# One message-passing graph layer: edge MLP, destination sums, normalised node update

A Trainium2 kernel in raw Bass, and a series of changes to it. Each change is traced through the code, then its result is given.

The edges are handled as 208 pairs of tile groups, up to 1024 edges each, over four buffer slots. In PE step s, `summing` adds the finished messages of pair s-2 into a PSUM window, `pre` computes the first layer (of pair s+1 once the six raw pairs are past), and `window` projects the destination nodes of pair s+3. The pool engine gathers source rows by indirect DMA, the sync engine loads edges and windows, the scalar engine applies Relu and copies windows into `rhs`, and the vector engine builds one-hot masks, adds gathered rows and accumulates sums into a ring. Node chunks are updated and normalised, and a general path handles edge lists that do not fit the windows. Counting semaphores such as `pe_steps`, `rhs_made`, `hsum_made` and `added` order the engines.

## The inputs

The reference program's inputs, by name, type and shape:

~~~text
x: float32 [12500, 64]
src: int32 [212500]
dst: int32 [212500]
edge_attr_32: float32 [212500, 32]
L0_gnn_mW1: float32 [160, 128]
L0_gnn_mb1: float32 [128]
L0_gnn_mW2: float32 [128, 64]
L0_gnn_mb2: float32 [64]
L0_gnn_uW1: float32 [128, 128]
L0_gnn_ub1: float32 [128]
L0_gnn_uW2: float32 [128, 64]
L0_gnn_ub2: float32 [64]
~~~

## The kernel

This version passes the check below. Parts that the changes do not touch are left out, as marked.

~~~python
from contextlib import ExitStack
from itertools import count as count_up
import concourse.bass as bass
from concourse import mybir
F32 = mybir.dt.float32
I32 = mybir.dt.int32
U8 = mybir.dt.uint8
ALU = mybir.AluOpType
ACT = mybir.ActivationFunctionType
AX_X = mybir.AxisListType.X
P = 128
N, E = 12500, 212500
D, DE, H = 64, 32, 128
EPS = 1e-5
TILES = 4
GE = TILES * P
PT = 2 * TILES
PW = PT * P
NG = -(-E // GE)
PAIRS = -(-E // PW)
SLOTS = 4
ITERS = PAIRS // SLOTS
LAST_PAIR = PAIRS - 1
LAST_COUNT = E - LAST_PAIR * PW
TAIL = LAST_COUNT - GE
ET = -(-E // P)
WIN = P - DE
WMAX = N - WIN
NC = 256
NP = NC // 2
CHUNKS = N // NC
LAST = (N - CHUNKS * NC) // 2
LAG = 6
ENDS = CHUNKS + 1 - (ITERS - LAG)
TURN = 8
RING = TURN * NC
DEG = 96
BLOCKS = CHUNKS + 1
PLACE_MAX = N - 1 + CHUNKS * NC
XZ = (BLOCKS - 1) * 2 * NC + 2 * NC + N - CHUNKS * NC
HIGH = (1 << 14) - NC
NEAR_END = PAIRS - 3
XC = PT * P
XN = N // XC
XLAST = (N - XN * XC) // 4
XL = 2
TABLE = [(q, P if q < XN else XLAST) for q in range(XN + 1)]
RAW = 6
FIRST = RAW + 1
PREP = 3
TWOS = 10
DFIRST = 6 * SLOTS
SI, SR = LAST_PAIR // 3, 3
ZEROS_ACT = (1, 3)
ZEROS_DVE = (0, 2, 4, 5, 6)
Q_FITS = 7
Q_WEIGHTS = 8
Q_DST = 4
Q_PAIRS = 8
X_AFTER = {0: 3, 1: 4, 3: 5, 5: 6}
ONES = 100
UPD, Y, SQUARES, SCALE, STORE, PUT = 0, 1, 2, 3, 4, 5
STAGES = ((UPD,), (Y,), (SQUARES,), (SCALE, PUT))
EARLY = 16
COL_FROM = 11
COL_EVERY = 2
COL_TILE = PT - 1
COL_ACT = 60
COL_LOADS = (12, 16, 12, 12, 8)
COL_DVE = 32
COL_GROUP = 6
DVE_FROM = COL_ACT
assert sum(COL_LOADS) == COL_ACT and all(n % 4 == 0 for n in COL_LOADS)
WORD = 4
COL_MADE = 6
BASE = 16512 + NC * WORD
TAB = (PAIRS + 2) // 2
LAST_ROWS = TILES - 1
LAST_TILES = ((LAST_ROWS, P), (TILES, TAIL))
GR = H + 1
SUM_ROWS = -(-(N + P) // P) * P
# ... lines 82 to 87 left out
def gnn_kernel(nc, x, xT, srcT, dst, dstT, edgeT, mW1, mb1, mW2T, mb2, uW1, ub1, uW2, ub2, out):
    table_src = nc.dram_tensor("table_src", (N, H), F32, kind="Internal").ap()
    table_dst = nc.dram_tensor("table_dst", (N, H), F32, kind="Internal").ap()
    sums_d = nc.dram_tensor("sums_d", (SUM_ROWS, GR), F32, kind="Internal").ap()
    with ExitStack() as ctx:
        def sb(name, shape, dt=F32):
            return ctx.enter_context(nc.sbuf_tensor(name, shape, dt))
        def pb(name, shape):
            return ctx.enter_context(nc.psum_tensor(name, shape, F32))
        def sem(name):
            return ctx.enter_context(nc.semaphore(name))
# ... lines 99 to 106 left out
        ring_i = both_i[DE:DE + 1, :]
        idx_all = sb("idx_all", [P, PAIRS * PT], I32)
        raw_x = sb("raw_x", [P, RAW - SLOTS, PT, D])
        gath = sb("gath", [P, SLOTS, PW])
        onehot = sb("onehot", [P, SLOTS, PT * WIN])
        lhs = sb("lhs", [P, SLOTS, PW])
        rhs = sb("rhs", [P, SLOTS, H])
        xwin = sb("xwin", [D + 1, SLOTS, WIN])
        hid = sb("hid", [P, SLOTS, PW])
        deg = sb("deg", [P, SLOTS])
        place = sb("place", [P, PAIRS])
        lane = sb("lane", [P, 1])
        col_f = sb("col_f", [P, 2 * TAB])
        col_tab = sb("col_tab", [P, 2, P], I32)
        col_x = sb("col_x", [D, SLOTS, P])
        root = sb("root", [P, 1])
        ident = sb("ident", [P, P])
        iota = sb("iota", [P, WIN])
        ones = sb("ones", [P, P])
# ... lines 126 to 268 left out
        block = ctx.enter_context(nc.Block())
        def after(eng, s, value):
            if not isinstance(value, int) or value > 0:
                eng.wait_ge(s, value)
        def let(eng):
            eng.sem_inc(passed, 1)
        def cols(start, count):
            return slice(start, start + count) if isinstance(start, int) else bass.ds(start, count)
        def spot(n):
            return n + n // NC * NC + NC
        def chunk(c, count):
            return cols(c * 2 * NC + NC, count)
        def sums_of(c, count):
            return cols(c * 2 * NC, count)
        def pair(it, k, back=0):
            it, k = it + (k - back) // SLOTS, (k - back) % SLOTS
            p = it * SLOTS + k
            return None if isinstance(p, int) and not 0 <= p < PAIRS else (p, it, k)
        def is_last(p):
            return isinstance(p, int) and p == LAST_PAIR
        def hot(k, j, m):
            return onehot[0:m, k, j * WIN:(j + 1) * WIN]
        def win(p, k):
            at = 2 * P + (p // 2 * P if isinstance(p, int) and p < PREP else 0)
            return ps_sum[(k + 1) % 2][0:WIN, at:at + P]
        def parts(p):
            return ((0, TILES, P), (TILES, 1, TAIL)) if is_last(p) else ((0, PT, P),)
        def tiles_of(p):
            return [(first + j, m) for first, t, m in parts(p) for j in range(t)]
        def rows_of(p):
            return LAST_ROWS if is_last(p) else PT
        def count_of(p):
            return LAST_COUNT if is_last(p) else PW
        def steps_for_pre(p):
            return 0 if isinstance(p, int) and p < 0 else p + 2 if is_raw(p) else p
        def steps_for_sum(p):
            return 0 if isinstance(p, int) and p < 0 else p + 3
        def steps_for_window(p):
            return p - 2
# ... lines 308 to 314 left out
            def end(i, stage):
                c = ITERS - LAG + i
                node(c, stage, NP if c < CHUNKS else LAST, i)
# ... lines 318 to 340 left out
        def is_raw(p):
            return isinstance(p, int) and p < RAW
        def raw(r, j):
            return hid[:, r, j * D:(j + 1) * D] if r < SLOTS else raw_x[:, r - SLOTS, j, :]
        def has_cols(p):
            return COL_FROM <= p < PAIRS and (p - COL_FROM) % COL_EVERY == 0
        def col_tile(p):
            return LAST_ROWS if is_last(p) else COL_TILE
        def gathers_of(p):
            return rows_of(p) if is_last(p) else PT - has_cols(p)
        def got(p):
            return 16 * sum(gathers_of(q) for q in range(RAW, p + 1) if q % SLOTS == p % SLOTS)
        def col_batches(p):
            return sum(has_cols(q) for q in range(COL_FROM, p + 1))
        def col_before(p):
            return next((q for q in range(p - SLOTS, COL_FROM - 1, -SLOTS) if has_cols(q)), None)
        def first_cols(p):
            return has_cols(p) and col_before(p) is None
        def zeroed_before(p):
            return sum(first_cols(q) for q in range(p + 1))
        def two_of(p):
            return 16 * len([q for q in range(TWOS, p + 1, 2) if q // 2 % 2 == p // 2 % 2])
        def edges_here(eng, p, it, k):
            eng.wait_ge(edge_in[k], it * 16 + 16) if p < TWOS else eng.wait_ge(edge_two_in[k // 2], two_of(p))
        def dst_here(eng, p, it, k):
            eng.wait_ge(dst_b_in[k], it * 16 + 16) if p < TWOS else eng.wait_ge(dst_two_in[k // 2], two_of(p))
        col_regs = count_up()
        def load_regs(eng, p, start, count):
            row, half = p % TAB, p // TAB
            regs = [eng.alloc_register(f"col{next(col_regs)}") for n in range(count)]
            for n in range(0, count, 32):
                eng.load(regs[n:n + 32], col_tab[row:row + 1, half, start + n:start + min(n + 32, count)])
            return regs
        def column(eng, reg):
            at = eng.snap(reg, donate=True, min_val=BASE, max_val=BASE + PLACE_MAX * WORD, out_of_modulus=WORD)
            return xz[0:D, NC:XZ].bitcast(U8)[:, bass.ds(at - BASE, WORD)].bitcast(F32)
        def copy_batch(eng, copy, k, start, regs):
            for n in range(0, len(regs), COL_GROUP):
                of = [column(eng, reg) for reg in regs[n:n + COL_GROUP]]
                for col in of:
                    eng.lower_ap(col)
                for j, col in enumerate(of):
                    ins = copy(col_x[:, k, start + n + j:start + n + j + 1], col)
            return ins
        def two_columns(eng, first, second):
            def wide(reg, start):
                low = BASE - (NC - start) * WORD
                at = eng.snap(reg, donate=True, min_val=low, max_val=low + PLACE_MAX * WORD, out_of_modulus=WORD)
                return xz[0:D, start:XZ].bitcast(U8)[:, bass.ds(at - low, (NC + 1) * WORD)].bitcast(I32)[:, ::NC]
            return wide(first, NC), wide(second, 0)
# ... lines 391 to 394 left out
                    for col in two:
                        nc.vector.lower_ap(col)
                for j, (first, second) in enumerate(of):
                    at = start + n + 2 * j
                    ins = nc.vector.tensor_tensor(to[:, at:at + 2].bitcast(I32), first, second, ALU.bitwise_or)
            return ins
        def wait_cols(eng, p):
            if p == COL_FROM:
                eng.wait_ge(cols_tabled, 6)
            if col_before(p) is not None:
                eng.wait_ge(pe_steps, steps_for_pre(col_before(p)))
            let(eng)
        def src_by_tile(p, j, m):
            return bass.IndirectOffsetOnAxis(ap=idx_all[0:m, p * PT + j:p * PT + j + 1], axis=0)
        HALVES = (slice(0, DFIRST * PT), slice(DFIRST * PT, NG * TILES))
        def free(c, slot):
            return c - slot if isinstance(c, int) else c
        def all_nodes(eng, node, looped=True):
            for c in range(1 if looped else CHUNKS):
                for k in range(UPD, STORE + 1):
                    node(c, k, NP)
# ... lines 416 to 419 left out
            for k in range(UPD, STORE + 1):
                node(CHUNKS, k, LAST)
        def tiles(eng, tile):
            tile(0, P)
            with eng.Fori(1, ET - 1) as t:
                tile(t, P)
            tile(ET - 1, E - (ET - 1) * P)
        def blocks(eng, part):
            part(0, P)
            with eng.Fori(1, N // P) as b:
                part(b, P)
            part(N // P, N % P)
        def stored(eng, phase):
            for k in range(SLOTS):
                eng.wait_ge(rows_stored[phase][k], 16 * sum(q % SLOTS == k for q, _ in TABLE))
        def blocks_of(i):
            return slice(i * XL * XC // NC, min((i + 1) * XL * XC // NC, BLOCKS))
# ... lines 437 to 454 left out
        def _(sp):
            def load_dst(half):
                at = HALVES[half]
                sp.dma_start(dst_i[:, at], dstT[:, at]).then_inc(dst_in[half], 16)
            def load_pair(p, it, k):
                count = count_of(p)
                after(sp, pe_steps, steps_for_pre(p - SLOTS))
                sp.dma_start(lhs[WIN:P, k, 0:count], edgeT[:, cols(p * PW, count)]).then_inc(edge_in[k], 16)
                here = dst[cols(p * PW, count)].rearrange("(a n) -> a n", a=1)
                sp.dma_start(dst_t[0:WIN, k, 0:count], here.broadcast_to([WIN, count])).then_inc(dst_b_in[k], 16)
            def load_two(p, it, k):
                count = count_of(p) + count_of(p + 1)
                sp.wait_ge(pe_steps, steps_for_pre(p + 1 - SLOTS))
                to = lhs[WIN:P, k:k + 2, :].rearrange("p s n -> p (s n)")[:, 0:count]
                sp.dma_start(to, edgeT[:, cols(p * PW, count)]).then_inc(edge_two_in[k // 2], 16)
                here = dst[cols(p * PW, count)].rearrange("(a n) -> a n", a=1)
                to = dst_t[0:WIN, k:k + 2, :].rearrange("p s n -> p (s n)")[:, 0:count]
                sp.dma_start(to, here.broadcast_to([WIN, count])).then_inc(dst_two_in[k // 2], 16)
            win_regs = []
            def load_window(p, it, k):
# ... lines 475 to 517 left out
            def step(it, k):
                if isinstance(it, int) and (it, k) == (0, 1):
                    load_dst(1)
                if (it, k) == (0, 2):
                    sp.dma_start(idx_all[:, EARLY * PT:], srcT[:, EARLY * PT:PAIRS * PT]).then_inc(idx_last_in, 16)
                if pair(it, k, -SLOTS):
                    load_window(*pair(it, k, -SLOTS))
                later = pair(it, k, -PREP)
                if later and later[0] < TWOS:
                    load_pair(*later)
                elif later and later[0] % 2 == 0:
                    load_two(*later)
# ... lines 530 to 534 left out
            with sp.Else():
                for p in range(PREP):
                    sp.wait_ge(edge_in[p], 16)
                    sp.wait_ge(dst_b_in[p], 16)
                    sp.wait_ge(win_in[p], 16)
                sp.wait_ge(win_in[PREP], 16)
                sp.wait_ge(idx_rest_in, 16)
                sp.wait_ge(onehot_made, 2)
                sp.wait_ge(lhs_made, 2)
                sp.dma_start(mb1b, mb1.broadcast_to([P, H])).then_inc(mb1_in, 16)
                sp.wait_ge(g_zero, 1)
                sp.dma_start(sums_d.rearrange("(r p) g -> p r g", p=P),
                             g_new.rearrange("p (a g) -> p a g", a=1).broadcast_to([P, SUM_ROWS // P, GR])).then_inc(g_cleared, 16)
                def load(t, m):
                    if isinstance(t, int) and t == 0:
                        sp.wait_ge(idx_first_in, 16)
                        for r in range(RAW):
                            sp.wait_ge(raw_got[r], 16 * PT)
                    after(sp, g_put, t * 16)
                    let(sp)
# ... lines 555 to 559 left out
                def back(b, m):
                    after(sp, g_turn, b)
                    sp.dma_start(g_old[0:m, :], sums_d[cols(b * P, m), :]).then_inc(g_back, 16)
# ... lines 563 to 565 left out
        def _(pool):
            def then(n, ins):
                ins.then_inc(consts, 1)
                pool.wait_ge(consts, n)
# ... lines 570 to 578 left out
            then(7, nc.gpsimd.memset(eps[:, :], EPS))
            then(8, nc.gpsimd.memset(xwin[D:D + 1, :, :], 1.0))
            then(9, nc.gpsimd.iota(lane[:, :], [[0, 1]], base=0, channel_multiplier=1,
                                   allow_small_or_imprecise_dtypes=True))
            then(10, nc.gpsimd.iota(upper[:, :], [[NC // SLOTS, PAIRS]], base=NC * (TURN - LAG) - WIN - NC * (SLOTS - 1) // SLOTS,
                                   channel_multiplier=0, allow_small_or_imprecise_dtypes=True))
            then(11, nc.gpsimd.memset(bound[:, NEAR_END:PAIRS], float(NC * CHUNKS)))
            pool.wait_ge(idx_first_in, 16)
            for r in range(RAW):
                if r > 0:
                    pool.wait_ge(raw_got[r - 1], 16 * PT)
                for j in range(PT):
                    pool.indirect_dma_start(raw(r, j), None, x, src_by_tile(r, j, P)).then_inc(raw_got[r], 16)
            pool.wait_ge(fits_ready, 1)
            fit = pool.value_load(fits[0:1, 0:1], min_val=0, max_val=1)
            stored(pool, 0)
            def step(it, k):
                p, it, k = pair(it, k)
                if is_raw(p):
                    return
                if p > RAW:
                    pool.wait_ge(gathered[(k - 1) % SLOTS], got(p - 1))
                tiles = tiles_of(p)[0:gathers_of(p)]
                for n, (j, m) in enumerate(tiles):
                    if n == 1 and p + 1 == EARLY:
                        pool.wait_ge(idx_last_in, 16)
                    if n == len(tiles) - 1 and RAW + SLOTS <= p + 1 < PAIRS:
                        pool.wait_ge(hsum_made, p + 1 - SLOTS + 1)
                    pool.indirect_dma_start(gath[0:m, k, j * H:(j + 1) * H], None, table_src, src_by_tile(p, j, m)).then_inc(gathered[k], 16)
            with pool.If(fit == 1):
                pool.wait_ge(idx_rest_in, 16)
                pairs(pool, step, lambda *chunk: None, lambda i: None)
            with pool.Else():
                stored(pool, 1)
                pool.wait_ge(lhs_made, 2)
                for p in range(PREP):
                    pool.wait_ge(edge_in[p], 16)
# ... lines 616 to 623 left out
                def tile(t, m):
# ... lines 625 to 633 left out
                    let(pool)
                    pool.indirect_dma_start(sums_d, bass.IndirectOffsetOnAxis(ap=g_iout[0:m, :], axis=0),
                                            g_new[0:m, :], None).then_inc(g_put, 16)
                tiles(pool, tile)
        @block.tensor
        def _(pe):
            pe.wait_ge(weights_in, 16)
            def window(p, it, k):
                pe.wait_ge(win_in[k], it * 16 + 16)
                pe.wait_ge(edge_w_in, 16)
                if not (isinstance(p, int) and p < PREP):
                    pe.wait_ge(rhs_made, p - 1)
                return nc.tensor.matmul(win(p, k), xwin[:, k, :], w_dst[:, :], start=True, stop=True)
            def turn_raw(p):
                pe.wait_ge(raw_got[p], 16 * PT)
                after(pe, hid_made, p - 1)
                for j in range(PT):
                    mm = nc.tensor.transpose(ps_pre[p % 2][0:D, j * P:(j + 1) * P], raw(p, j), ident[:, :])
                mm.then_inc(raw_turned, 1)
            zeroed = {i: (xdeg_zero_act, n + 1) for n, i in enumerate(ZEROS_ACT)}
            zeroed |= {i: (xdeg_zero_dve, n + 2) for n, i in enumerate(ZEROS_DVE)}
            def make_rows(phase, q, m):
                kk, w = ((P, w_src), (D, w_dst))[phase]
                pe.wait_ge(x_in[q // XL], 16)
                pe.wait_ge(*zeroed[q // XL])
                after(pe, rows_out[phase], q - 1)
                for j in range(PT if m == P else 4):
# ... lines 661 to 664 left out
            for q, m in TABLE:
# ... lines 666 to 675 left out
                if q == Q_WEIGHTS:
                    pe.wait_ge(node_w_in, 16 * 7)
                    nc.tensor.matmul(ps_node[:, 0:H], mw2t[:, :], uw1b[:, :], start=True, stop=True)
                    nc.tensor.matmul(ps_node[0:DEG + 1, H:2 * H], mb2c[:, :], uw1b[:, :], start=True, stop=True).then_inc(node_w, 1)
            pe.wait_ge(fits_ready, 1)
            fit = pe.value_load(fits[0:1, 0:1], min_val=0, max_val=1)
            def pre(p, it, k):
                to = ps_pre[k % 2]
                pe.wait_ge(lhs_made, p + 1)
                edges_here(pe, p, it, k)
                pe.wait_ge(rhs_made, p + 1)
                if is_raw(p):
                    pe.wait_ge(raw_copied, p + 1)
                    pe.wait_ge(raw_zero, 1)
                    for j in range(PT):
                        nc.tensor.matmul(to[:, j * H:(j + 1) * H], lhs[:, k, j * P:(j + 1) * P], rhs[:, k, :], start=True, stop=False)
                        mm = nc.tensor.matmul(to[:, j * H:(j + 1) * H], raw_t[:, j * P:(j + 1) * P], w_src[:, :], start=False, stop=True)
                    mm.then_inc(raw_pre, 1)
                    return
                pe.wait_ge(hsum_made, p - 1)
                for j, m in tiles_of(p):
                    by_cols = has_cols(p) and (j == col_tile(p) or j == TILES and is_last(p))
# ... lines 698 to 706 left out
            def summing(p, it, k):
                bank = ps_sum[k % 2]
                pe.wait_ge(hid_made, p + 1)
                if is_last(p):
                    pe.wait_ge(last_made, len(LAST_TILES))
                pe.wait_ge(onehot_made, p + 1)
                after(pe, added, 2 * (p - 1))
                pe.wait_ge(rhs_made, min(p + SLOTS, PAIRS) if isinstance(p, int) else p + SLOTS)
                for j, m in tiles_of(p):
                    nc.tensor.matmul(bank[:, 0:WIN], hid[0:m, k, j * H:(j + 1) * H], hot(k, j, m),
                                     start=(j == 0), stop=(m == TAIL or j == PT - 1))
                return nc.tensor.matmul(bank[:, P:P + WIN], deg[0:WIN, k:k + 1].broadcast_to([WIN, P]), ident[0:WIN, 0:WIN],
                                        start=True, stop=True)
            def step(it, k):
                before = pair(it, k, 1)
                if it * SLOTS + k == COL_MADE + 1:
                    pe.wait_ge(cols_listed, 2)
                    for half in range(2):
                        ins = nc.tensor.transpose(ps_node[0:TAB, half * P:(half + 1) * P], col_f[:, half * TAB:(half + 1) * TAB], ident[:, :])
                    ins.then_inc(cols_turned, 1)
                if before and is_raw(before[0]) and before[0] > 0:
                    turn_raw(before[0])
                if pair(it, k, 2):
                    done = summing(*pair(it, k, 2))
                if before and is_raw(before[0]):
                    pre(*before)
                if pair(it, k, -1) and not is_raw(pair(it, k, -1)[0]):
                    done = pre(*pair(it, k, -1))
                if pair(it, k, -PREP):
                    done = window(*pair(it, k, -PREP))
                done.then_inc(pe_steps, 1)
            def tail(i):
                if i in (0, 2):
                    summing(*pair(ITERS, 0, 2 - i // 2)).then_inc(pe_steps, 1)
            def node(c, k, m, i=0, general=False):
                bank = ps_ends[i]
                if k == UPD:
                    if general:
                        pe.wait_ge(g_copied, 2 * (N // P + 1))
                    else:
                        done = {CHUNKS - 1: NEAR_END, CHUNKS: PAIRS}[c] if isinstance(c, int) and c >= CHUNKS - 1 else (c + (LAG - 1)) * SLOTS
                        pe.wait_ge(added, 2 * done)
                        if i:
                            pe.wait_ge(hsum_made, PAIRS - 1)
                    after(pe, yout_made, free(c, i))
                    if isinstance(c, int) or not general:
# ... lines 753 to 761 left out
                    nc.tensor.matmul(bank[:, 0:2 * m], w_x[DEG:DEG + 1, :], degs, start=False, stop=False)
                    nc.tensor.matmul(bank[:, 0:2 * m], w_x[0:D, :], xz[0:D, at], start=False, stop=True).then_inc(upd_pre, 1)
                if k == Y:
                    if c == 0:
# ... lines 766 to 774 left out
            with pe.If(fit == 1):
                pe.wait_ge(rows_out[0], len(TABLE))
                turn_raw(0)
                pe.wait_ge(w_dst_in, 32)
# ... lines 779 to 782 left out
            with pe.Else():
                pe.wait_ge(rows_out[0], len(TABLE))
                pe.wait_ge(w_dst_in, 32)
                for q, m in TABLE:
                    make_rows(1, q, m)
                def tile(t, m):
                    pe.wait_ge(g_e_in, t * 16 + 16)
                    pe.wait_ge(g_col, t + 1)
                    nc.tensor.matmul(ps_pre[0][0:m, 0:H], g_e[:, 0:m], g_w, start=True, stop=True)
                    nc.tensor.transpose(ps_turn[0][0:m, 0:m], g_col_b[0:m, 0:m], ident[0:m, 0:m]).then_inc(g_mm, 1)
                    pe.wait_ge(g_ready, t + 1)
                    nc.tensor.matmul(ps_sum[0][0:m, 0:GR], g_same[0:m, 0:m], g_h[0:m, :], start=True, stop=True).then_inc(g_comb, 1)
                tiles(pe, tile)
                def part(b, m):
                    pe.wait_ge(g_back, b * 16 + 16)
                    after(pe, g_copied, 2 * b)
                    nc.tensor.transpose(ps_turn[0][:, 0:m], g_old[0:m, 0:H], ident[0:m, 0:m])
                    nc.tensor.transpose(ps_turn[1][0:DEG + 1, 0:m], g_old[0:m, GR - DEG - 1:GR], ident[0:m, 0:m]).then_inc(g_turn, 1)
                blocks(pe, part)
                all_nodes(pe, lambda c, k, m: node(c, k, m, 0, True), looped=False)
        @block.scalar
        def _(act):
# ... lines 805 to 807 left out
            def zeros(i):
                to = xz_by[D:P, blocks_of(i), NC:2 * NC]
                of = ones[D:P, 0:1].rearrange("p (a b) -> p a b", a=1).broadcast_to([P - D, to.shape[1], NC])
                nc.scalar.activation(to, of, ACT.Copy, scale=0.0).then_inc(xdeg_zero_act, 1)
# ... lines 812 to 820 left out
            def copy_raw(p):
                act.wait_ge(raw_turned, p + 1)
                after(act, raw_pre, p)
                nc.scalar.copy(raw_t[0:D, :], ps_pre[p % 2][0:D, :]).then_inc(raw_copied, 1)
            def copy_window(p, it, k):
                act.wait_ge(first_wins, 1) if isinstance(p, int) and p < PREP else act.wait_ge(pe_steps, steps_for_window(p))
                after(act, added, 2 * (p - SLOTS))
                nc.scalar.copy(rhs[0:WIN, k, :], win(p, k)).then_inc(rhs_made, 1)
            def copy_rows(q, m):
                act.wait_ge(rows_made, q + 1)
                after(act, rows_stored[0][q % SLOTS], q // SLOTS * 16)
                width = XC if m == P else 4 * H
                nc.scalar.copy(rows[0][0:m, q % SLOTS, 0:width], ps_pre[q % 2][0:m, 0:width]).then_inc(rows_out[0], 1)
# ... lines 834 to 844 left out
            def first_regs(p):
                wait_cols(act, p)
                act_regs.append(load_regs(act, p, 0, COL_LOADS[0]))
            def relu_raw(p):
                after(act, pe_steps, steps_for_sum(p - SLOTS))
                act.wait_ge(raw_pre, p + 1)
                nc.scalar.activation(hid[:, p % SLOTS, :], ps_pre[p % 2][:, :], ACT.Relu).then_inc(hid_made, 1)
                act.wait_ge(hid_made, p + 1)
                act.sem_inc(hsum_made, 1)
            def relu(p, it, k):
                act.wait_ge(hsum_made, p + 1)
                h = hid[:, k, 0:rows_of(p) * H]
                nc.scalar.activation(h, h, ACT.Relu).then_inc(hid_made, 1)
            def relu_last(p, it, k):
                act.wait_ge(pe_steps, steps_for_pre(p))
                for j, m in LAST_TILES:
                    at = slice(j * H, (j + 1) * H)
                    nc.scalar.activation(hid[0:m, k, at], ps_pre[k % 2][0:m, at], ACT.Relu).then_inc(last_made, 1)
            def step(it, k):
                before = pair(it, k, 1)
                if before and is_raw(before[0]):
                    if before[0] > 0:
                        copy_raw(before[0])
                    relu_raw(before[0])
                elif before:
                    relu(*before)
                p = it * SLOTS + k
                to = (k + 2) % SLOTS
                if has_cols(p + 2):
                    if p + 2 == COL_FROM:
                        first_regs(p + 2)
                    held = act_regs.pop() + load_regs(act, p + 2, COL_LOADS[0], COL_LOADS[1])
                    copy_batch(act, nc.scalar.copy, to, 0, held)
                    start = len(held)
                    for count in COL_LOADS[2:]:
                        done = copy_batch(act, nc.scalar.copy, to, start, load_regs(act, p + 2, start, count))
                        start += count
                    done.then_inc(cols_act, 1)
                if p + 2 >= COL_FROM and has_cols(p + 3):
                    first_regs(p + 3)
                if p + 2 == LAST_PAIR:
                    act.wait_ge(pe_steps, steps_for_pre(PAIRS - SLOTS))
                    let(act)
                    held = load_regs(act, PAIRS, 0, TAIL)
                    copy_batch(act, nc.scalar.copy, PAIRS % SLOTS, 0, held).then_inc(cols_act, 1)
                if pair(it, k, 1 - PREP) and pair(it, k, 1 - PREP)[0] >= PREP:
                    copy_window(*pair(it, k, 1 - PREP))
            def tail(i):
                if i == 0:
                    relu_last(*pair(ITERS, 0, 1))
                if i == 1:
                    relu(*pair(ITERS, 0, 1))
            def node(c, k, m, i=0):
                if k == UPD:
                    act.wait_ge(upd_pre, c + 1)
                    after(act, y_pre, free(c, i))
                    nc.scalar.activation(upd[:, i, 0:2 * m], ps_ends[i][:, 0:2 * m], ACT.Relu, bias=ub1c[:, 0:1]).then_inc(upd_made, 1)
                if k == SQUARES:
                    act.wait_ge(y_pre, c + 1)
                    after(act, yout_made, free(c, i))
                    for j in range(2):
                        nc.scalar.activation(sq[0:m, i, j, :], ps_ends[i][0:m, 2 * P + j * D:2 * P + (j + 1) * D], ACT.Square,
                                             accum_out=stat[0:m, i, 2, j:j + 1]).then_inc(var_made, 1)
                    act.wait_ge(var_made, 2 * c + 2)
                    nc.scalar.activation(stat[0:m, i, 3, :], stat[0:m, i, 2, :], ACT.Sqrt, bias=eps[0:m, 0:1],
# ... lines 910 to 922 left out
                def part(b, m):
                    act.wait_ge(g_turn, b + 1)
                    at = b * P + b // (NC // P) * NC
                    nc.scalar.copy(xz[:, cols(at, m)], ps_turn[0][:, 0:m]).then_inc(g_copied, 1)
                    nc.scalar.copy(xz[DEG:DEG + 1, cols(at + NC, m)], ps_turn[1][DEG:DEG + 1, 0:m]).then_inc(g_copied, 1)
# ... lines 928 to 931 left out
        def _(dve):
            steps = [0]
            def link(ins):
                steps[0] += 1
                ins.then_inc(chain, 1)
                dve.wait_ge(chain, steps[0])
            def zeros(i):
                nc.vector.memset(xz_by[D:P, blocks_of(i), NC:2 * NC], 0.0).then_inc(xdeg_zero_dve, 1)
# ... lines 940 to 953 left out
            for lo, hi, ba in sets:
                link(nc.vector.tensor_scalar(lo, lo, float(WMAX), None, ALU.min))
                link(nc.vector.tensor_tensor(hi, hi, lo, ALU.subtract))
                link(nc.vector.tensor_scalar(hi, hi, float(WIN - 1), 0.0, ALU.subtract, ALU.max))
                nc.vector.tensor_reduce(ba, hi, AX_X, ALU.add).then_inc(bad_made, 1)
            low_by_row = low[:, :].rearrange("p (a r) -> p a r", a=1).broadcast_to([SI, SI, SR])
            diagonal = ident[0:SI, 0:SI].rearrange("p (i a) -> p i a", a=1).broadcast_to([SI, SI, SR])
# ... lines 961 to 968 left out
            link(nc.vector.tensor_tensor(latest[:, :], latest[:, :], ps_sum[0][0:1, PAIRS:PAIRS + 1], ALU.add))
            nc.vector.tensor_scalar(fits[:, :], latest[:, :], 0.0, None, ALU.is_equal).then_inc(fits_ready, 1)
            nc.vector.tensor_copy(start_i[:, :], ps_sum[0][0:1, 0:PAIRS])
            link(nc.vector.tensor_copy(start_b[:, :], ps_sum[0][:, 0:PAIRS]))
            link(nc.vector.tensor_copy(ps_iota[:, WIN:WIN + PAIRS], start_b[:, :]))
            def relative(half):
# ... lines 975 to 981 left out
                starts = ps_iota[:, WIN + groups_of.start:WIN + groups_of.stop].rearrange("p (s a) -> p s a", a=1)
                nc.vector.tensor_tensor(by_group, by_group, starts.broadcast_to([P, count, PT]), ALU.subtract).then_inc(dst_made, 1)
                dve.wait_ge(dst_made, 2 * half + 2)
            relative(0)
# ... lines 986 to 988 left out
            def onehots(p, it, k):
                after(dve, pe_steps, steps_for_sum(p - SLOTS))
                for first, t, m in parts(p):
                    to = onehot[0:m, k, first * WIN:(first + t) * WIN].rearrange("p (t w) -> p t w", t=t)
                    at = dst_rel[0:m, cols(p * PT + first, t)].rearrange("p (t a) -> p t a", a=1)
                    nums = ps_iota[0:m, 0:WIN].rearrange("p (a w) -> p a w", a=1)
                    ins = nc.vector.tensor_tensor(to, nums.broadcast_to([m, t, WIN]), at.broadcast_to([m, t, WIN]), ALU.is_equal)
                ins.then_inc(onehot_made, 1)
            def turned(p, it, k):
                count = count_of(p)
                dst_here(dve, p, it, k)
                after(dve, pe_steps, steps_for_sum(p - SLOTS))
                whole = lhs[0:WIN, k, 0:count]
                nc.vector.tensor_scalar(whole, whole.bitcast(I32), place[0:WIN, cols(p, 1)], 0.0, ALU.is_equal,
                                        ALU.add, accum_out=deg[0:WIN, k:k + 1]).then_inc(lhs_made, 1)
            for p in range(2):
                turned(p, 0, p)
                onehots(p, 0, p)
            nc.vector.memset(xz_by[:, 0:5, 0:NC], 0.0).then_inc(cleared, 1)
            nc.vector.memset(xz_by[0:D, 5:BLOCKS, 0:NC], 0.0).then_inc(cleared, 1)
            nc.vector.memset(xz[0:D, BLOCKS * 2 * NC:XZ], 0.0).then_inc(cleared, 1)
            for i in range(1, -(-N // RING)):
                ins = (nc.vector.tensor_scalar(turns, start_b[DE:DE + 1, :], float(RING), None, ALU.is_ge) if i == 1 else
                       nc.vector.scalar_tensor_tensor(out=turns, in0=start_b[DE:DE + 1, :], scalar=float(i * RING), in1=turns, op0=ALU.is_ge, op1=ALU.add))
                link(ins)
            nc.vector.scalar_tensor_tensor(out=ring_i[:, :], in0=turns, scalar=float(-RING), in1=start_b[DE:DE + 1, :], op0=ALU.mult,
                                           op1=ALU.add).then_inc(rings_made, 1)
            dve.wait_ge(fits_ready, 1)
            fit = dve.value_load(fits[0:1, 0:1], min_val=0, max_val=1)
            def add_gathered(p, it, k):
                if isinstance(p, int) and p == RAW:
                    dve.wait_ge(hsum_made, RAW)
                dve.wait_ge(pe_steps, steps_for_pre(p))
                dve.wait_ge(gathered[k], got(p))
                if first_cols(p):
                    dve.wait_ge(gath_zero, zeroed_before(p))
                if is_last(p):
                    dve.wait_ge(last_made, len(LAST_TILES))
                at = slice(0, rows_of(p) * H)
                nc.vector.tensor_tensor(hid[:, k, at], ps_pre[k % 2][:, at], gath[:, k, at], ALU.add).then_inc(hsum_made, 1)
                if first_cols(p + SLOTS):
                    dve.wait_ge(hsum_made, p + 1)
                    nc.vector.memset(gath[:, k, COL_TILE * H:PW], 0.0).then_inc(gath_zero, 1)
            starts = {}
            def load_starts(p):
                regs = [dve.alloc_register(f"start{p + i}") for i in range(SLOTS)]
                dve.load(regs, ring_i[0:1, p:p + SLOTS])
                starts.update((p + i, reg) for i, reg in enumerate(regs))
            def place_sums(p):
                at = bass.ds(dve.snap(starts.pop(p), donate=True, min_val=0, max_val=RING - 1), WIN)
                dve.lower_ap(agg[:, at])
                dve.lower_ap(deg_sum[:, at])
                return at
            def add_sums(p, it, k, at=None):
                if at is None:
                    at = place_sums(p)
                dve.wait_ge(pe_steps, steps_for_sum(p))
                after(dve, added, 2 * p)
                after(dve, ring_zero, zeroed[0])
                nc.vector.tensor_tensor(agg[:, at], agg[:, at], ps_sum[k % 2][:, 0:WIN], ALU.add).then_inc(added, 1)
                nc.vector.tensor_tensor(deg_sum[:, at], deg_sum[:, at], ps_sum[k % 2][DEG:DEG + 1, P:P + WIN], ALU.add).then_inc(added, 1)
            zeroed = [0]
            def clear(at):
                for sums in (agg, deg_sum):
                    nc.vector.memset(sums[:, at], 0.0).then_inc(ring_zero, 1)
                    zeroed[0] += 1
            def step(it, k):
                if isinstance(it, int) and (it, k) == (1, 0):
                    relative(1)
                before = pair(it, k, 1)
                if before and not is_raw(before[0]):
                    add_gathered(*before)
                if not (isinstance(it, int) and pair(it, k)[0] < 2):
                    onehots(*pair(it, k))
                p = it * SLOTS + k
                if p % SLOTS == SLOTS - 1:
                    load_starts(p - SLOTS + 1)
                at = place_sums(p - 3) if p >= 3 else None
                if p == COL_MADE:
                    dve.wait_ge(idx_last_in, 16)
                    for at_f, at_i in ((slice(0, LAST_PAIR), slice(COL_TILE, LAST_PAIR * PT, PT)),
                                       (slice(LAST_PAIR, 2 * TAB), slice(LAST_PAIR * PT + LAST_ROWS, LAST_PAIR * PT + LAST_ROWS + 2 * TAB - LAST_PAIR))):
                        nc.vector.tensor_copy(col_f[:, at_f], idx_all[:, at_i]).then_inc(cols_listed, 1)
                if p == COL_MADE + 2:
                    dve.wait_ge(cols_turned, 1)
                    table = col_tab[0:TAB, :, :]
                    parts_of = tuple((col_tab[0:TAB, :, at], float(low)) for at, low in (
                        (slice(0, DVE_FROM), BASE), (slice(DVE_FROM, P, 2), BASE), (slice(DVE_FROM + 1, P, 2), BASE - NC * WORD)))
                    nc.vector.tensor_copy(table, ps_node[0:TAB, 0:2 * P].rearrange("p (h n) -> p h n", n=P)).then_inc(cols_tabled, 1)
                    dve.wait_ge(cols_tabled, 1)
                    nc.vector.tensor_scalar(high_i[0:TAB, :, :], table, HIGH, 2, ALU.bitwise_and, ALU.logical_shift_left).then_inc(cols_tabled, 1)
                    dve.wait_ge(cols_tabled, 2)
                    nc.vector.scalar_tensor_tensor(out=table, in0=table, scalar=float(WORD), in1=high_i[0:TAB, :, :], op0=ALU.mult,
                                                   op1=ALU.add).then_inc(cols_tabled, 1)
                    dve.wait_ge(cols_tabled, 3)
                    for to, low in parts_of:
                        nc.vector.tensor_scalar(to, to, low, None, ALU.add).then_inc(cols_tabled, 1)
                if has_cols(p + 1):
                    to, start = (k + 1) % SLOTS, DVE_FROM + COL_DVE
                    done = join_batch(col_x[:, to, :], start, load_regs(dve, p + 1, start, P - start))
                    done.then_inc(cols_dve, 1)
                if has_cols(p + 2):
                    wait_cols(dve, p + 2)
                after_this = pair(it, k, -1)
                if after_this and after_this[0] >= 2:
                    turned(*after_this)
                if pair(it, k, 3):
                    add_sums(*pair(it, k, 3), at)
                if has_cols(p + 2):
                    to = (k + 2) % SLOTS
                    held = load_regs(dve, p + 2, DVE_FROM, COL_DVE)
                    join_batch(col_x[:, to, :], DVE_FROM, held).then_inc(cols_dve, 1)
            def tail(i):
                if i == 0:
                    add_gathered(*pair(ITERS, 0, 1))
                if i == 1:
                    add_sums(*pair(ITERS, 0, 3))
                if i == 2:
                    add_sums(*pair(ITERS, 0, 2))
                if i == 3:
                    add_sums(*pair(ITERS, 0, 1))
            def node(c, k, m, i=0, general=False):
                whole = [m, 2, D]
                if k == SCALE:
# ... lines 1113 to 1117 left out
                    yc = ps_ends[i][0:m, 2 * P:2 * P + 2 * D].rearrange("p (j f) -> p j f", j=2)
                    nc.vector.tensor_tensor(yout[0:m, i, :, :], yc, inv.broadcast_to(whole), ALU.mult).then_inc(yout_made, 1)
                    if not general and c + TURN <= CHUNKS:
                        clear(cols(c * NC % RING, NC))
# ... lines 1122 to 1153 left out
                    def then(ins, n):
                        ins.then_inc(g_step, 1)
                        dve.wait_ge(g_step, t * 10 + n)
# ... lines 1157 to 1176 left out
def kernel(**inputs):
# ... lines 1178 to 1182 left out
    def by_tile(a):
        return _np.pad(a, (0, NG * GE - E)).reshape(NG * TILES, P).T
# ... lines 1185 to 1193 left out
    for name, a in zip(names, laid):
        a = _np.ascontiguousarray(a)
        arrays[f"in_{name}_dram"] = a
        args.append(nc.dram_tensor(f"in_{name}_dram", a.shape, _mybir.dt.from_np(a.dtype), kind="ExternalInput").ap())
    args.append(nc.dram_tensor("out_0_dram", (N, D), F32, kind="ExternalOutput").ap())
# ... lines 1199 to 1202 left out
~~~

## The check

Each version is built for the chip and then run in the instruction-level simulator with its race detector on. The run must end, and the outputs must be finite and agree with the reference within bounds. A version can fail by a data race (a PSUM bank conflict among them), a semaphore race, a deadlock, NaN or inf, wrong values, a read of memory that it has not written, or a refusal by the build. The simulator fills memory that was never written with NaN and refuses most reads of bytes that still belong to an earlier tile.

## Change 1, to the kernel above

~~~diff
--- before.py
+++ after.py
@@ -401,9 +401,6 @@
         def wait_cols(eng, p):
             if p == COL_FROM:
                 eng.wait_ge(cols_tabled, 6)
-            if col_before(p) is not None:
-                eng.wait_ge(pe_steps, steps_for_pre(col_before(p)))
-            let(eng)
         def src_by_tile(p, j, m):
             return bass.IndirectOffsetOnAxis(ap=idx_all[0:m, p * PT + j:p * PT + j + 1], axis=0)
         HALVES = (slice(0, DFIRST * PT), slice(DFIRST * PT, NG * TILES))
@@ -640,8 +637,9 @@
             pe.wait_ge(weights_in, 16)
             def window(p, it, k):
                 pe.wait_ge(win_in[k], it * 16 + 16)
-                pe.wait_ge(edge_w_in, 16)
-                if not (isinstance(p, int) and p < PREP):
+                if isinstance(p, int) and p < PREP:
+                    pe.wait_ge(edge_w_in, 16)
+                elif p < PREP + 2:
                     pe.wait_ge(rhs_made, p - 1)
                 return nc.tensor.matmul(win(p, k), xwin[:, k, :], w_dst[:, :], start=True, stop=True)
             def turn_raw(p):
@@ -683,8 +681,8 @@
                 to = ps_pre[k % 2]
                 pe.wait_ge(lhs_made, p + 1)
                 edges_here(pe, p, it, k)
-                pe.wait_ge(rhs_made, p + 1)
                 if is_raw(p):
+                    pe.wait_ge(rhs_made, p + 1)
                     pe.wait_ge(raw_copied, p + 1)
                     pe.wait_ge(raw_zero, 1)
                     for j in range(PT):
@@ -1048,6 +1046,7 @@
                 nc.vector.tensor_tensor(agg[:, at], agg[:, at], ps_sum[k % 2][:, 0:WIN], ALU.add).then_inc(added, 1)
                 nc.vector.tensor_tensor(deg_sum[:, at], deg_sum[:, at], ps_sum[k % 2][DEG:DEG + 1, P:P + WIN], ALU.add).then_inc(added, 1)
             zeroed = [0]
+            awaited = [0]
             def clear(at):
                 for sums in (agg, deg_sum):
                     nc.vector.memset(sums[:, at], 0.0).then_inc(ring_zero, 1)
~~~

The edit drops the `pe_steps` wait and `let` from `wait_cols`, the `rhs_made` wait from `pre` for pairs that are not raw, and the `edge_w_in` or `rhs_made` wait from later `window` calls. Two things are to be checked: whether `col_x` slots are rewritten only after `pre` has read them, and whether remaining waits order `copy_window` before the matmuls that read `rhs` or overwrite its PSUM window.

Scalar step p fills the `col_x` slot of pair p+2, which `pre` of pair p-2 read last; that `pre` belongs to PE step p-3 and is reported as `pe_steps` p-2. Step p opens with `relu` of pair p-1, held until `add_gathered` of that pair has raised `hsum_made` to p, and that addition waited for `pe_steps` p-1. Vector step p starts with the same `add_gathered`, ahead of both `join_batch` calls. Each writer is behind p-1, past the p-2 it needs, and `let` only raised `passed`.

In PE step s, `summing` of pair s-2 comes before `pre` and `window` and waits for `rhs_made` s+2. `pre` of pair s+1 needs s+2 copies. `window` of pair s+3 replaces the window of pair s+1 (pair 4 that of pair 0), so it needs s+2 as well. Steps 0 and 1 have no `summing`; their windows, pairs 3 and 4, keep `pe.wait_ge(rhs_made, p - 1)`. The first pair that is not raw, 6, has its `pre` in step 5. Every read and overwrite is ordered.

Verdict: it passes the check.

Result: the version passed the check.

## Change 2, on top of change 1

~~~diff
--- before.py
+++ after.py
@@ -113,7 +113,7 @@
         rhs = sb("rhs", [P, SLOTS, H])
         xwin = sb("xwin", [D + 1, SLOTS, WIN])
         hid = sb("hid", [P, SLOTS, PW])
-        deg = sb("deg", [P, SLOTS])
+        deg = sb("deg", [P, 2 * SLOTS])
         place = sb("place", [P, PAIRS])
         lane = sb("lane", [P, 1])
         col_f = sb("col_f", [P, 2 * TAB])
@@ -284,6 +284,8 @@
             it, k = it + (k - back) // SLOTS, (k - back) % SLOTS
             p = it * SLOTS + k
             return None if isinstance(p, int) and not 0 <= p < PAIRS else (p, it, k)
+        def deg_of(p):
+            return deg[0:WIN, p % (2 * SLOTS):p % (2 * SLOTS) + 1]
         def is_last(p):
             return isinstance(p, int) and p == LAST_PAIR
         def hot(k, j, m):
@@ -593,14 +595,15 @@
                 p, it, k = pair(it, k)
                 if is_raw(p):
                     return
-                if p > RAW:
-                    pool.wait_ge(gathered[(k - 1) % SLOTS], got(p - 1))
-                tiles = tiles_of(p)[0:gathers_of(p)]
-                for n, (j, m) in enumerate(tiles):
-                    if n == 1 and p + 1 == EARLY:
-                        pool.wait_ge(idx_last_in, 16)
-                    if n == len(tiles) - 1 and RAW + SLOTS <= p + 1 < PAIRS:
-                        pool.wait_ge(hsum_made, p + 1 - SLOTS + 1)
+                if p >= RAW + SLOTS:
+                    pool.wait_ge(hsum_made, p - SLOTS + 1)
+                if p == EARLY:
+                    pool.wait_ge(idx_last_in, 16)
+                let(pool)
+                for n, (j, m) in enumerate(tiles_of(p)[0:gathers_of(p)]):
+                    if n == 1 and p > RAW:
+                        pool.wait_ge(gathered[(k - 1) % SLOTS], got(p - 1))
+                        let(pool)
                     pool.indirect_dma_start(gath[0:m, k, j * H:(j + 1) * H], None, table_src, src_by_tile(p, j, m)).then_inc(gathered[k], 16)
             with pool.If(fit == 1):
                 pool.wait_ge(idx_rest_in, 16)
@@ -637,9 +640,8 @@
             pe.wait_ge(weights_in, 16)
             def window(p, it, k):
                 pe.wait_ge(win_in[k], it * 16 + 16)
-                if isinstance(p, int) and p < PREP:
-                    pe.wait_ge(edge_w_in, 16)
-                elif p < PREP + 2:
+                pe.wait_ge(edge_w_in, 16)
+                if not (isinstance(p, int) and p < PREP):
                     pe.wait_ge(rhs_made, p - 1)
                 return nc.tensor.matmul(win(p, k), xwin[:, k, :], w_dst[:, :], start=True, stop=True)
             def turn_raw(p):
@@ -713,7 +715,7 @@
                 for j, m in tiles_of(p):
                     nc.tensor.matmul(bank[:, 0:WIN], hid[0:m, k, j * H:(j + 1) * H], hot(k, j, m),
                                      start=(j == 0), stop=(m == TAIL or j == PT - 1))
-                return nc.tensor.matmul(bank[:, P:P + WIN], deg[0:WIN, k:k + 1].broadcast_to([WIN, P]), ident[0:WIN, 0:WIN],
+                return nc.tensor.matmul(bank[:, P:P + WIN], deg_of(p).broadcast_to([WIN, P]), ident[0:WIN, 0:WIN],
                                         start=True, stop=True)
             def step(it, k):
                 before = pair(it, k, 1)
@@ -858,6 +860,10 @@
                 for j, m in LAST_TILES:
                     at = slice(j * H, (j + 1) * H)
                     nc.scalar.activation(hid[0:m, k, at], ps_pre[k % 2][0:m, at], ACT.Relu).then_inc(last_made, 1)
+            def window_at(it, k):
+                at = pair(it, k, 1 - PREP)
+                if at and at[0] >= PREP:
+                    copy_window(*at)
             def step(it, k):
                 before = pair(it, k, 1)
                 if before and is_raw(before[0]):
@@ -874,6 +880,8 @@
                     held = act_regs.pop() + load_regs(act, p + 2, COL_LOADS[0], COL_LOADS[1])
                     copy_batch(act, nc.scalar.copy, to, 0, held)
                     start = len(held)
+                window_at(it, k)
+                if has_cols(p + 2):
                     for count in COL_LOADS[2:]:
                         done = copy_batch(act, nc.scalar.copy, to, start, load_regs(act, p + 2, start, count))
                         start += count
@@ -885,8 +893,6 @@
                     let(act)
                     held = load_regs(act, PAIRS, 0, TAIL)
                     copy_batch(act, nc.scalar.copy, PAIRS % SLOTS, 0, held).then_inc(cols_act, 1)
-                if pair(it, k, 1 - PREP) and pair(it, k, 1 - PREP)[0] >= PREP:
-                    copy_window(*pair(it, k, 1 - PREP))
             def tail(i):
                 if i == 0:
                     relu_last(*pair(ITERS, 0, 1))
@@ -995,10 +1001,9 @@
             def turned(p, it, k):
                 count = count_of(p)
                 dst_here(dve, p, it, k)
-                after(dve, pe_steps, steps_for_sum(p - SLOTS))
                 whole = lhs[0:WIN, k, 0:count]
                 nc.vector.tensor_scalar(whole, whole.bitcast(I32), place[0:WIN, cols(p, 1)], 0.0, ALU.is_equal,
-                                        ALU.add, accum_out=deg[0:WIN, k:k + 1]).then_inc(lhs_made, 1)
+                                        ALU.add, accum_out=deg_of(p)).then_inc(lhs_made, 1)
             for p in range(2):
                 turned(p, 0, p)
                 onehots(p, 0, p)
@@ -1042,7 +1047,9 @@
                     at = place_sums(p)
                 dve.wait_ge(pe_steps, steps_for_sum(p))
                 after(dve, added, 2 * p)
-                after(dve, ring_zero, zeroed[0])
+                if zeroed[0] > awaited[0]:
+                    dve.wait_ge(ring_zero, zeroed[0])
+                    awaited[0] = zeroed[0]
                 nc.vector.tensor_tensor(agg[:, at], agg[:, at], ps_sum[k % 2][:, 0:WIN], ALU.add).then_inc(added, 1)
                 nc.vector.tensor_tensor(deg_sum[:, at], deg_sum[:, at], ps_sum[k % 2][DEG:DEG + 1, P:P + WIN], ALU.add).then_inc(added, 1)
             zeroed = [0]
~~~

The edit gives `deg` eight columns, removes the `pe_steps` wait from `turned`, reorders the pool engine's gather waits, moves `copy_window` earlier, restores the `window` waits and skips repeated `ring_zero` waits. Two things are to be checked: whether `turned` overwrites `lhs` and `deg` only after the matmuls that read them, and whether each gather into `gath` follows the `add_gathered` that read that slot.

`turned` rewrites `lhs[0:WIN, k]`, last read by `pre` of pair p-4. It first waits in `dst_here` for the slot's DMA, which the sync engine issues after `steps_for_pre(p - SLOTS)` in `load_pair`, or after the `pre` steps of both old pairs in `load_two`. `deg_of(p)` is column p % 8, last read by `summing` of pair p-8 in PE step p-6, reported as `pe_steps` p-5. `turned(p)` stands in vector step p-1, where `onehots` of pair p-1 has already waited for `steps_for_sum` of pair p-5, that is p-2. Both are free when written.

Pairs 6 to 9 are the first pairs to gather into the four `gath` slots. From pair 10 on the pool engine waits for `hsum_made` p-3 ahead of the first gather. Raw pairs supply six counts and each `add_gathered` one, so p-3 means that the addition of pair p-4, same slot, has finished. `window_at` replaces the closing call of the scalar step, so each window is still copied once.

Verdict: it passes the check.

Result: the version passed the check.

## Change 3, on top of change 1

~~~diff
--- before.py
+++ after.py
@@ -1040,9 +1040,12 @@
             def add_sums(p, it, k, at=None):
                 if at is None:
                     at = place_sums(p)
-                dve.wait_ge(pe_steps, steps_for_sum(p))
+                if p >= PAIRS - SLOTS:
+                    dve.wait_ge(pe_steps, steps_for_sum(p))
                 after(dve, added, 2 * p)
-                after(dve, ring_zero, zeroed[0])
+                if zeroed[0] > awaited[0]:
+                    dve.wait_ge(ring_zero, zeroed[0])
+                    awaited[0] = zeroed[0]
                 nc.vector.tensor_tensor(agg[:, at], agg[:, at], ps_sum[k % 2][:, 0:WIN], ALU.add).then_inc(added, 1)
                 nc.vector.tensor_tensor(deg_sum[:, at], deg_sum[:, at], ps_sum[k % 2][DEG:DEG + 1, P:P + WIN], ALU.add).then_inc(added, 1)
             zeroed = [0]
~~~

The edit makes `add_sums` wait on `pe_steps` only for the last `SLOTS` pairs, and on `ring_zero` only when `clear` has added to `zeroed` since the last wait. Two things are to be checked: whether an earlier vector-engine wait covers `summing` of the pair whose `ps_sum` bank is read, and whether every `clear` of `agg` and `deg_sum` is awaited before the next addition there.

In vector step s, `add_sums` reads the bank of pair s-3, written by `summing` in PE step s-1 and reported as `pe_steps` s. `window` of pair s+2 writes the same bank in that PE step, under the same count. Ahead of `add_sums` in vector step s stands `turned` of pair s+1, whose `after(dve, pe_steps, steps_for_sum(p - SLOTS))` waits for (s+1-4)+3 = s. The next `summing` into the bank, pair s-1, waits for `added` 2 * (s-2), which includes these additions. `turned` ends with pair 207 in step 206, covering pair 203. Step 207 handles pair 204 = `PAIRS - SLOTS`, where the explicit wait begins; pairs 205 to 207 in `tail` have it too.

`clear` issues two memsets, each adding one to `ring_zero`, and raises `zeroed[0]` by two. The first `add_sums` emitted afterwards sees `zeroed[0] > awaited[0]` and waits for the whole count, so both buffers are covered. Where the numbers are equal, no memset stands between this addition and a wait that the vector queue has already passed.

Verdict: it passes the check.

Result: the version passed the check.

## Change 4, on top of change 2

~~~diff
--- before.py
+++ after.py
@@ -113,7 +113,7 @@
         rhs = sb("rhs", [P, SLOTS, H])
         xwin = sb("xwin", [D + 1, SLOTS, WIN])
         hid = sb("hid", [P, SLOTS, PW])
-        deg = sb("deg", [P, 2 * SLOTS])
+        deg = sb("deg", [P, SLOTS])
         place = sb("place", [P, PAIRS])
         lane = sb("lane", [P, 1])
         col_f = sb("col_f", [P, 2 * TAB])
@@ -584,8 +584,6 @@
             then(11, nc.gpsimd.memset(bound[:, NEAR_END:PAIRS], float(NC * CHUNKS)))
             pool.wait_ge(idx_first_in, 16)
             for r in range(RAW):
-                if r > 0:
-                    pool.wait_ge(raw_got[r - 1], 16 * PT)
                 for j in range(PT):
                     pool.indirect_dma_start(raw(r, j), None, x, src_by_tile(r, j, P)).then_inc(raw_got[r], 16)
             pool.wait_ge(fits_ready, 1)
@@ -683,8 +681,8 @@
                 to = ps_pre[k % 2]
                 pe.wait_ge(lhs_made, p + 1)
                 edges_here(pe, p, it, k)
+                pe.wait_ge(rhs_made, p + 1)
                 if is_raw(p):
-                    pe.wait_ge(rhs_made, p + 1)
                     pe.wait_ge(raw_copied, p + 1)
                     pe.wait_ge(raw_zero, 1)
                     for j in range(PT):
@@ -715,7 +713,7 @@
                 for j, m in tiles_of(p):
                     nc.tensor.matmul(bank[:, 0:WIN], hid[0:m, k, j * H:(j + 1) * H], hot(k, j, m),
                                      start=(j == 0), stop=(m == TAIL or j == PT - 1))
-                return nc.tensor.matmul(bank[:, P:P + WIN], deg_of(p).broadcast_to([WIN, P]), ident[0:WIN, 0:WIN],
+                return nc.tensor.matmul(bank[:, P:P + WIN], deg[0:WIN, k:k + 1].broadcast_to([WIN, P]), ident[0:WIN, 0:WIN],
                                         start=True, stop=True)
             def step(it, k):
                 before = pair(it, k, 1)
@@ -860,10 +858,6 @@
                 for j, m in LAST_TILES:
                     at = slice(j * H, (j + 1) * H)
                     nc.scalar.activation(hid[0:m, k, at], ps_pre[k % 2][0:m, at], ACT.Relu).then_inc(last_made, 1)
-            def window_at(it, k):
-                at = pair(it, k, 1 - PREP)
-                if at and at[0] >= PREP:
-                    copy_window(*at)
             def step(it, k):
                 before = pair(it, k, 1)
                 if before and is_raw(before[0]):
@@ -880,8 +874,6 @@
                     held = act_regs.pop() + load_regs(act, p + 2, COL_LOADS[0], COL_LOADS[1])
                     copy_batch(act, nc.scalar.copy, to, 0, held)
                     start = len(held)
-                window_at(it, k)
-                if has_cols(p + 2):
                     for count in COL_LOADS[2:]:
                         done = copy_batch(act, nc.scalar.copy, to, start, load_regs(act, p + 2, start, count))
                         start += count
@@ -893,6 +885,8 @@
                     let(act)
                     held = load_regs(act, PAIRS, 0, TAIL)
                     copy_batch(act, nc.scalar.copy, PAIRS % SLOTS, 0, held).then_inc(cols_act, 1)
+                if pair(it, k, 1 - PREP) and pair(it, k, 1 - PREP)[0] >= PREP:
+                    copy_window(*pair(it, k, 1 - PREP))
             def tail(i):
                 if i == 0:
                     relu_last(*pair(ITERS, 0, 1))
@@ -1001,9 +995,10 @@
             def turned(p, it, k):
                 count = count_of(p)
                 dst_here(dve, p, it, k)
+                after(dve, pe_steps, steps_for_sum(p - SLOTS))
                 whole = lhs[0:WIN, k, 0:count]
                 nc.vector.tensor_scalar(whole, whole.bitcast(I32), place[0:WIN, cols(p, 1)], 0.0, ALU.is_equal,
-                                        ALU.add, accum_out=deg_of(p)).then_inc(lhs_made, 1)
+                                        ALU.add, accum_out=deg[0:WIN, k:k + 1]).then_inc(lhs_made, 1)
             for p in range(2):
                 turned(p, 0, p)
                 onehots(p, 0, p)
@@ -1047,13 +1042,10 @@
                     at = place_sums(p)
                 dve.wait_ge(pe_steps, steps_for_sum(p))
                 after(dve, added, 2 * p)
-                if zeroed[0] > awaited[0]:
-                    dve.wait_ge(ring_zero, zeroed[0])
-                    awaited[0] = zeroed[0]
+                after(dve, ring_zero, zeroed[0])
                 nc.vector.tensor_tensor(agg[:, at], agg[:, at], ps_sum[k % 2][:, 0:WIN], ALU.add).then_inc(added, 1)
                 nc.vector.tensor_tensor(deg_sum[:, at], deg_sum[:, at], ps_sum[k % 2][DEG:DEG + 1, P:P + WIN], ALU.add).then_inc(added, 1)
             zeroed = [0]
-            awaited = [0]
             def clear(at):
                 for sums in (agg, deg_sum):
                     nc.vector.memset(sums[:, at], 0.0).then_inc(ring_zero, 1)
~~~

The edit returns `deg`, `turned`, `copy_window`, the `rhs_made` wait in `pre` and the `ring_zero` wait to their earlier forms, and removes the `raw_got` waits between raw gathers. Two things are to be checked: whether the DMA queue can hold all raw gathers issued without a wait, and whether `turned` rewrites a column of the four-column `deg` only after `summing` has read it.

`RAW` times `PT` is 48 raw gathers of 128 rows. With 16 completion descriptors each, that is 48 * 144 = 6,912 per side. Pair 6 adds eight gathers and pair 7 one before the pool engine waits on `gathered`, so 57 gathers need 8,208. The Trainium skill, page "DMA: Bandwidth & Descriptors", places each ring on 16 partitions and makes a descriptor 16 bytes; 16 KiB per partition gives 16,384 entries. The destinations `raw(r, j)` are disjoint, and every `raw_got[r]` counts only its own 128.

`deg[0:WIN, k:k + 1]` is shared by pairs p and p-4. `summing` of pair p-4 reads it in PE step p-2, whose last matmul raises `pe_steps` to p-1; matmuls finish in program order, so the count covers the read. `turned` of pair p now has `after(dve, pe_steps, steps_for_sum(p - SLOTS))`, which is (p-4)+3 = p-1. Pairs 0 to 3 have no earlier reader and get a bound of 0. The four columns are rewritten only after use.

Verdict: it passes the check.

Result: the version passed the check.

## Change 5, to the kernel above

~~~diff
--- before.py
+++ after.py
@@ -63,7 +63,7 @@
 STAGES = ((UPD,), (Y,), (SQUARES,), (SCALE, PUT))
 EARLY = 16
 COL_FROM = 11
-COL_EVERY = 2
+COL_EVERY = LAST_PAIR - 11
 COL_TILE = PT - 1
 COL_ACT = 60
 COL_LOADS = (12, 16, 12, 12, 8)
@@ -585,8 +585,6 @@
             then(11, nc.gpsimd.memset(bound[:, NEAR_END:PAIRS], float(NC * CHUNKS)))
             pool.wait_ge(idx_first_in, 16)
             for r in range(RAW):
-                if r > 0:
-                    pool.wait_ge(raw_got[r - 1], 16 * PT)
                 for j in range(PT):
                     pool.indirect_dma_start(raw(r, j), None, x, src_by_tile(r, j, P)).then_inc(raw_got[r], 16)
             pool.wait_ge(fits_ready, 1)
@@ -596,14 +594,15 @@
                 p, it, k = pair(it, k)
                 if is_raw(p):
                     return
-                if p > RAW:
-                    pool.wait_ge(gathered[(k - 1) % SLOTS], got(p - 1))
-                tiles = tiles_of(p)[0:gathers_of(p)]
-                for n, (j, m) in enumerate(tiles):
-                    if n == 1 and p + 1 == EARLY:
-                        pool.wait_ge(idx_last_in, 16)
-                    if n == len(tiles) - 1 and RAW + SLOTS <= p + 1 < PAIRS:
-                        pool.wait_ge(hsum_made, p + 1 - SLOTS + 1)
+                if p >= RAW + SLOTS:
+                    pool.wait_ge(hsum_made, p - SLOTS + 1)
+                if p == EARLY:
+                    pool.wait_ge(idx_last_in, 16)
+                let(pool)
+                for n, (j, m) in enumerate(tiles_of(p)[0:gathers_of(p)]):
+                    if n == 1 and p > RAW:
+                        pool.wait_ge(gathered[(k - 1) % SLOTS], got(p - 1))
+                        let(pool)
                     pool.indirect_dma_start(gath[0:m, k, j * H:(j + 1) * H], None, table_src, src_by_tile(p, j, m)).then_inc(gathered[k], 16)
             with pool.If(fit == 1):
                 pool.wait_ge(idx_rest_in, 16)
~~~

The edit sets `COL_EVERY` so that only `COL_FROM` and `LAST_PAIR` use columns, removes the `raw_got` waits between raw gathers, and reorders the waits in the pool engine's `step`. Two things are to be checked: whether the DMA queue can hold every raw gather issued without a wait, and whether `gath` at `COL_TILE` is zeroed, gathered and read in order for each pair.

The raw loop issues 6 * 8 = 48 gathers of 128 rows, each with 16 completion descriptors: 6,912 per side. Pair 6 and the first gather of pair 7 bring 57 gathers, 8,208 descriptors, before the wait on `gathered`. By the Trainium skill, page "DMA: Bandwidth & Descriptors", a ring lies on 16 partitions and a descriptor takes 16 bytes, so 16 KiB per partition holds 16,384. Each `raw_got[r]` is raised by its own pair alone.

`has_cols` holds for 11 and 207, both in slot 3. After `add_gathered` of pair 7 the vector engine zeroes tile 7 there and raises `gath_zero`. Pair 11 gathers tiles 0 to 6, disjoint from the memset, and its `add_gathered` waits for `gath_zero` 1. Pair 15 gathers all eight tiles, after `pool.wait_ge(hsum_made, p - SLOTS + 1)` with the value 12, the addition of pair 11. Pairs such as 13 gather a real tile 7. Pair 207 reads `rows_of` = 3 tiles and gathers three, so tile 7 plays no part there. The contents are right at each read.

Verdict: it passes the check.

Result: the version passed the check.

## Change 6, on top of change 2

~~~diff
--- before.py
+++ after.py
@@ -403,6 +403,9 @@
         def wait_cols(eng, p):
             if p == COL_FROM:
                 eng.wait_ge(cols_tabled, 6)
+            if col_before(p) is not None:
+                eng.wait_ge(pe_steps, steps_for_pre(col_before(p)))
+            let(eng)
         def src_by_tile(p, j, m):
             return bass.IndirectOffsetOnAxis(ap=idx_all[0:m, p * PT + j:p * PT + j + 1], axis=0)
         HALVES = (slice(0, DFIRST * PT), slice(DFIRST * PT, NG * TILES))
@@ -595,15 +598,14 @@
                 p, it, k = pair(it, k)
                 if is_raw(p):
                     return
-                if p >= RAW + SLOTS:
-                    pool.wait_ge(hsum_made, p - SLOTS + 1)
-                if p == EARLY:
-                    pool.wait_ge(idx_last_in, 16)
-                let(pool)
-                for n, (j, m) in enumerate(tiles_of(p)[0:gathers_of(p)]):
-                    if n == 1 and p > RAW:
-                        pool.wait_ge(gathered[(k - 1) % SLOTS], got(p - 1))
-                        let(pool)
+                if p > RAW:
+                    pool.wait_ge(gathered[(k - 1) % SLOTS], got(p - 1))
+                tiles = tiles_of(p)[0:gathers_of(p)]
+                for n, (j, m) in enumerate(tiles):
+                    if n == 1 and p + 1 == EARLY:
+                        pool.wait_ge(idx_last_in, 16)
+                    if n == len(tiles) - 1 and RAW + SLOTS <= p + 1 < PAIRS:
+                        pool.wait_ge(hsum_made, p + 1 - SLOTS + 1)
                     pool.indirect_dma_start(gath[0:m, k, j * H:(j + 1) * H], None, table_src, src_by_tile(p, j, m)).then_inc(gathered[k], 16)
             with pool.If(fit == 1):
                 pool.wait_ge(idx_rest_in, 16)
~~~

The edit restores the `pe_steps` wait and `let` in `wait_cols` and returns the pool engine's `step` to waiting for the previous pair's gathers first and for `hsum_made` before its last gather. Two things are to be checked: whether the `hsum_made` wait covers the next pair's reuse of its `gath` slot, and whether the restored waits can all be met without a cycle among the engines.

Before its last gather of pair p the pool engine waits for `hsum_made` (p+1)-4+1 = p-2. Six raw pairs and one count per `add_gathered` make p-2 the addition of pair p-3, whose slot is that of pair p+1. All gathers of pair p+1 come later on the pool queue, so the slot has been read. The condition starts at p+1 = 10, the first reuse by a pair, since no earlier pair has gathered into the slots of pairs 6 to 9.

That addition needs gathers of pair p-3, already issued, and PE step p-4, which uses nothing of pair p, so the pool wait closes no circle. In scalar step p, `wait_cols` for pair p+3 asks for `steps_for_pre(p-1)`, that is p-1; `window_at` earlier in the step has already waited for `steps_for_window(p+2)` = p. In vector step p, `wait_cols` for pair p+2 asks for p-2, and `add_gathered` of pair p-1 opened the step with p-1. Both restored waits are met when reached, and `let` only raises `passed`.

Verdict: it passes the check.

Result: the version passed the check.
